# A change to a kernel

A Trainium2 kernel in raw Bass. Each change is traced through the code before it is run; then its result is given, and at the end why.

## The inputs

The reference program's inputs, by name, type and shape:

~~~text
x: float32 [64, 32, 512]
ctx_1024: float32 [64, 257, 512]
mask_Bx1x1xS2_fk0: float32 [64, 1, 1, 257]
L0_xattn_Wq: float32 [512, 512]
L0_xattn_bq: float32 [512]
L0_xattn_Wk: float32 [512, 512]
L0_xattn_bk: float32 [512]
L0_xattn_Wv: float32 [512, 512]
L0_xattn_bv: float32 [512]
L0_xattn_Wo: float32 [512, 512]
L0_xattn_bo: float32 [512]
L0_attn_in_proj_w: float32 [512, 2048]
L0_attn_conv_w: float32 [1024, 1, 4]
L0_attn_conv_b: float32 [1024]
L0_attn_x_proj_w: float32 [1024, 33]
L0_attn_dt_w: float32 [1024]
L0_attn_dt_b: float32 [1024]
L0_attn_A_log: float32 [1024, 16]
L0_attn_D: float32 [1024]
L0_attn_out_proj_w: float32 [1024, 512]
L0_ffn_w1: float32 [2048, 512]
L0_ffn_b1: float32 [2048]
L0_ffn_w2: float32 [512, 2048]
L0_ffn_b2: float32 [512]
~~~

## The kernel

This version passes the check below. Parts that the changes do not touch are left out, as marked.

~~~python
from contextlib import ExitStack
import concourse.bass as bass
import numpy as np
from concourse import mybir
P = 128
ALU = mybir.AluOpType
ACT = mybir.ActivationFunctionType
AX = mybir.AxisListType
F32 = mybir.dt.float32
BF16 = mybir.dt.bfloat16
RMAX = bass.bass_isa.ReduceOp.max
B, S, D = 64, 32, 512
KEYS = 257
H, DEPTH = 16, 32
DI, NS, TAPS = 1024, 16, 4
FF = 2048
DC, IC, FC = D // P, DI // P, FF // P
# ... lines 18 to 28 left out
def wait(engine, semaphore, value):
    if isinstance(value, int) and value <= 0:
        return
    engine.wait_ge(semaphore, value)
def perceiver_kernel(nc, x, ctx_kv, mask, Wq, bq, Wk, bk, Wv, bv, Wo, bo, Win, conv_w, conv_b, Wx,
                     dt_w, dt_b, A_log, Dskip, Wout, w1, b1, w2, b2, ident_f, ident_b, out):
    x_rows = x.rearrange("b s d -> (b s) d")
    out_rows = out.rearrange("b s d -> (b s) d")
    mask_rows = mask.rearrange("b x y k -> (b x y) k")
    bias_dram = nc.dram_tensor("bias_dram", [B, D], F32, kind="Internal").ap()
    bcd_dram = nc.dram_tensor("bcd_dram", [2 * NS + 1, P], F32, kind="Internal").ap()
# ... lines 40 to 44 left out
    with ExitStack() as ctx:
        def sem(name):
            return ctx.enter_context(nc.semaphore(name))
        bank = [ctx.enter_context(nc.psum_tensor(f"bank{i}", [P, 512], F32)) for i in range(8)]
        def keep(name, shape, dt=F32):
            return ctx.enter_context(nc.sbuf_tensor(name, shape, dt))
        idf = keep("idf", [P, P])
# ... lines 52 to 65 left out
        wx_sb = sb("wx_sb", [P, IC, 2 * NS + 1])
# ... lines 67 to 71 left out
        A_sb = sb("A_sb", [P, IC, NS])
# ... lines 73 to 81 left out
        bcd = sb("bcd", [2 * NS + 1, P])
        before_rows = taken[0]
        BC = sb("BC", [P, 2 * NS + 1, P])
# ... lines 85 to 105 left out
        dA = sb("dA", [P, 2, NS * BT, S])
        hb = sb("hb", [P, 2, NS, P])
# ... lines 108 to 170 left out
        k_copied = sem("k_copied")
# ... lines 172 to 193 left out
        ln_rstd = [sem(f"ln_rstd{i}") for i in range(3)]
        ln_done = [sem(f"ln_done{i}") for i in range(3)]
        xn2T_psum = sem("xn2T_psum")
        xn2T_copied = sem("xn2T_copied")
        in_psum = sem("in_psum")
        xpad_ready = sem("xpad_ready")
        xpad_zeroed = sem("xpad_zeroed")
        zs_ready = sem("zs_ready")
        tap_done = sem("tap_done")
        conv_done = sem("conv_done")
        xs_ready = sem("xs_ready")
# ... lines 205 to 218 stand in the diff
        y_ready = sem("y_ready")
        out_psum = sem("out_psum")
        x2_ready = sem("x2_ready")
        x1_kept = sem("x1_kept")
        x2_stored = sem("x2_stored")
        max_step = sem("max_step")
        xn3T_psum = sem("xn3T_psum")
        xn3T_copied = sem("xn3T_copied")
        xn3_stored = sem("xn3_stored")
        wf_loaded = [sem(f"wf_loaded{i}") for i in range(4)]
        w_max = sem("w_max")
# ... lines 230 to 245 left out
        hq_ready = sem("hq_ready")
        y_psum = sem("y_psum")
        row_step = sem("row_step")
        row_prep = sem("row_prep")
        xb_ready = sem("xb_ready")
        b1_loaded = sem("b1_loaded")
        f_scaled = sem("f_scaled")
        fmax_step = sem("fmax_step")
        o_ready = sem("o_ready")
        x2_loaded = [sem(f"x2_loaded{q}") for q in range(4)]
        out_stored = [sem("out_stored0"), sem("out_stored1")]
# ... lines 257 to 271 stand in the diff
        def schedule(part, engine):
            part.load_context(0)
            part.kv_transpose(0, 0)
            part.load_context(1)
            part.kv_values(0, 0)
            part.kv_values(0, 1)
            part.kv_keys(0, None, None, None, None, False)
            part.keys_copy(0, 0)
# ... lines 280 to 285 stand in the diff
            part.q_spread(0)
            def interval(ta, tm, to, more):
                here, front, back = ta is not None, tm is not None, to is not None
                for b in range(BT):
                    following = here and (b < BT - 1 or more)
                    g = ta * BT + b if here else None
                    keys = DC * (g + 2) if following else 0
                    def place(name):
                        if back:
                            part.decays(to, FINISH_DECAYS.get((b, name), ()))
                            part.scans(to, FINISH.get((b, name), ()))
                        if front:
                            part.decays(tm, BEGIN_DECAYS.get((b, name), ()))
                            part.scans(tm, BEGIN.get((b, name), ()))
                        if not front and not back:
# ... lines 301 to 306 stand in the diff
                    if here:
                        part.scores(g, ta, b, to)
                    if following:
                        part.kv_transpose(g + 1, ta + 2 if b == BT - 1 else 0)
                        if not isinstance(g, int) or g + 2 < B:
# ... lines 312 to 323 stand in the diff
                    place("m")
                    if b == 2 and front:
                        part.rows_load(tm, 0)
                        part.mamba_steps(tm)
                    if b == 2 and here and more:
                        part.ln_q_rows(ta + 1)
                    if b == 3 and back:
                        part.out_rows(to)
                    if b == 3 and here and more:
                        part.q_product(ta + 1)
                        part.q_spread(ta + 1)
                    if following:
                        part.kv_keys(g + 1, b, ta, tm, to, more)
                        part.keys_copy(g + 1, 0)
                    if here:
                        part.normalise(g)
                    if b == 0 and front:
                        part.mamba_rows(tm)
# ... lines 342 to 344 left out
                    if b == 0 and front:
                        part.mamba_transpose(tm, keys)
                    if b == 0 and here:
                        part.transpose_p(g)
                    if b == 0 and front:
                        part.mamba_in(tm, keys)
                    place("t")
                    if b == 0 and front:
                        part.mamba_pad(tm)
                        if not here:
                            part.weights_transpose(0)
                    if b == 2 and front:
                        part.mamba_softplus(tm)
                        part.mamba_gate(tm, keys)
                    place("b")
                    if b > 0 and here:
                        part.transpose_p(g)
                    if b == 0 and front:
                        part.mamba_taps(tm)
                    if b == 1 and front:
                        part.mamba_silu(tm)
                        if not here:
                            part.weights_transpose(1)
                    place("p")
                    if b == 3 and front:
                        part.mamba_skip(tm)
                    if b == 2 and front:
                        part.rows_load(tm, 1)
# ... lines 373 to 378 stand in the diff
                        part.mamba_gated(to)
                    if b == 2 and front:
                        part.mamba_dt(tm)
                    if here:
                        part.weigh_values(g, ta, b)
                    if b == 2 and here and not front:
                        part.bias_table()
                    place("w")
                    if b == 2 and back:
                        part.mamba_out(to)
                    if following:
                        part.kv_values(g + 1, 1)
                    if b == 2 and here and more:
                        part.q_transpose(ta + 1)
                    if b == 2 and front:
                        part.gate_silu(tm)
                    place("d")
                    if b == 1 and front:
                        part.mamba_bcd(tm, keys)
                    if b == 2 and back and not front:
                        part.ffn_prefetch()
                    if b == 2 and back:
                        part.out_sum(to)
                        part.out_norm(to)
                    place("e")
                    if b == 3 and front:
                        part.mamba_keep(tm)
                    if b == 3 and back:
                        part.out_transpose(to, keys)
                    if b == 3 and here:
                        part.wo_product(ta, keys)
# ... lines 410 to 414 left out
            interval(NT - 1, NT - 2, NT - 3, False)
            interval(None, NT - 1, NT - 2, False)
            interval(None, None, NT - 1, False)
        class Part:
            def load_context(self, g): pass
            def weights_prepare(self, b, name): pass
            def weights_load(self): pass
            def weights_transpose(self, i): pass
            def kv_transpose(self, g, rows): pass
            def kv_keys(self, g, b, ta, tm, to, more): pass
            def keys_copy(self, g, j): pass
# ... lines 426 to 431 stand in the diff
            def q_spread(self, t): pass
            def residual(self, t): pass
            def load_bias(self, t): pass
            def bias_table(self): pass
            def scores(self, g, t, b, to): pass
            def softmax(self, g): pass
            def normalise(self, g): pass
            def transpose_p(self, g): pass
            def weigh_values(self, g, t, b): pass
            def wo_product(self, t, keys): pass
            def x1_write(self, t): pass
            def mamba_norm(self, t): pass
            def mamba_rows(self, t): pass
            def mamba_transpose(self, t, keys): pass
            def mamba_in(self, t, keys): pass
            def mamba_pad(self, t): pass
            def mamba_taps(self, t): pass
            def mamba_conv(self, t): pass
            def mamba_silu(self, t): pass
            def mamba_gate(self, t, keys): pass
            def gate_silu(self, t): pass
# ... lines 453 to 458 stand in the diff
            def mamba_skip(self, t): pass
            def decays(self, t, halves): pass
            def scans(self, t, steps): pass
            def mamba_gated(self, t): pass
# ... lines 463 to 469 stand in the diff
            return bass.ds(t * P, P)
        def wT_in(n):
            return bank[2 + n % 4][:, 0:256].bitcast(BF16).rearrange("p (k q) -> p k q", k=4)
        def wT_out(n):
            if n < FC:
                return w1qT[:, :, n * P:(n + 1) * P]
            j, q = (n - FC) // 4, (n - FC) % 4
            return w2qT[:, 4 * q:4 * (q + 1), j * P:(j + 1) * P]
        def weight_piece(w, i):
            if i < 2:
                return w[0][FF // 2 * i:FF // 2 * (i + 1), :].rearrange("(i p) d -> p i d", p=P)
# ... lines 481 to 487 left out
        def tiles(n):
            return min(n, NT) if isinstance(n, int) else n
        def whole(c):
            return c == IC - 1
        def apart(engine):
            engine.sem_inc(passed, 1)
        KV_DMAS, EARLY_DMAS, OTHER_DMAS = 13, 3, 8
        @block.sync
        def _(sp):
            with nc.allow_non_contiguous_dma(reason="small vectors, once"):
                sp.dma_start(idf[:], ident_f).then_inc(kv_loaded, 16)
# ... lines 499 to 508 left out
            class Loads(Part):
                def load_context(self, g):
# ... lines 511 to 514 left out
                    sp.dma_start(maskb[:], mask_rows[g].partition_broadcast(P)).then_inc(mask_loaded, 16)
# ... lines 516 to 520 left out
                def load_bias(self, t):
                    if isinstance(t, int) and t == 0:
                        return
                    if isinstance(t, int) and t == 1:
                        sp.wait_ge(x1_ready, 1)
                    sp.wait_ge(xbo_ready, t)
                    self.bias_rows_load(t)
                def bias_rows_load(self, t):
                    for i in range(BT):
                        row = bias_dram[bass.ds(t * BT + i, 1), :].broadcast_to([S, D])
                        sp.dma_start(bo_sb[i * S:(i + 1) * S, :], row).then_inc(bias_loaded, 16)
                def load_x(self, t):
                    wait(sp, xbo_ready, t)
                    wait(sp, ln_done[0], t)
                    sp.dma_start(x_sb[:], x_rows[tile_rows(t), :]).then_inc(x_loaded, 16)
                    if isinstance(t, int) and t == 0:
                        rest_of_setup()
# ... lines 538 to 550 stand in the diff
                    apart(sp)
                    sp.dma_start(BC[:, NS * i:NS * (i + 1), :], bcd_dram[NS * i:NS * (i + 1)].partition_broadcast(P)
                                 ).then_inc(bc_loaded[i], 16)
                def out_sum(self, t):
                    sp.wait_ge(x2_ready, t + 1)
                    apart(sp)
                    sp.dma_start(x2_dram[tile_rows(t), :], x2[:]).then_inc(x2_stored, 16)
                def out_transpose(self, t, keys):
                    sp.wait_ge(xn3T_copied, t + 1)
                    apart(sp)
                    sp.dma_start(xn3_dram[:, :, tile_rows(t)], xn3T[:]).then_inc(xn3_stored, 16)
# ... lines 562 to 573 left out
                def weights_load(self):
                    sp.wait_ge(wo_psum, NT)
                    sp.wait_ge(x1_ready, NT)
                    for i in range(4):
                        sp.wait_ge(wq_stored[i], 16)
                    sp.dma_start(w1q, w1q_dram.rearrange("(i p) d -> p i d", p=P)).then_inc(wq_loaded[0], 16)
                    sp.dma_start(w2q, w2q_dram.rearrange("(j p) f -> p j f", p=P)).then_inc(wq_loaded[1], 16)
                    with nc.allow_non_contiguous_dma(reason="small vectors, once"):
                        sp.dma_start(fs[:, 0, :], b1.rearrange("(i p) -> p i", p=P)).then_inc(b1_loaded, 16)
                        sp.dma_start(sw2_dram.rearrange("o (j p) -> p (o j)", p=P), fs[:, 3, 0:DC]
                                     ).then_inc(sw2_stored, 16)
# ... lines 585 to 590 left out
            def rest_of_setup():
                sp.dma_start(wstage[1][:, DC * D:].rearrange("p (c n) -> p c n", n=D),
                             Wq.rearrange("(c p) n -> p c n", p=P)).then_inc(early_loaded, 16)
                sp.dma_start(bo_sb[:], bo.partition_broadcast(P)).then_inc(early_loaded, 16)
# ... lines 595 to 615 left out
            sp.dma_start(srow, sw2_dram[0].partition_broadcast(P)).then_inc(sw2_loaded, 16)
            sp.dma_start(brow, b2.partition_broadcast(P)).then_inc(sw2_loaded, 16)
            for q in range(4):
                sp.dma_start(x2r[:, q, :], x2_dram[tile_rows(q), :]).then_inc(x2_loaded[q], 16)
            def store_rows(j, q):
                sp.wait_ge(o_ready, j + 3)
                sp.dma_start(out_rows[tile_rows(j), :], orow[:, q % 2, :]).then_inc(out_stored[q % 2], 16)
# ... lines 623 to 631 left out
        def _(pe):
            pe.wait_ge(kv_loaded, 16 * KV_DMAS)
            pe.wait_ge(last_rows, 16)
            for c in range(DC):
                last = pe.transpose(bank[0][:, c * B:(c + 1) * B], ln_out[0:B, c * P:(c + 1) * P], idf[0:B, 0:B])
# ... lines 637 to 645 left out
            class Products(Part):
                def kv_transpose(self, g, rows):
                    wait(pe, v_copied, 2 * g)
                    wait(pe, xnT_copied, 1 if isinstance(g, int) and g == 1 else rows)
                    pe.wait_ge(ctx_loaded, 16 * (g + 1))
                    for i in range(2):
                        for c in (2 * i, 2 * i + 1):
                            for h in range(2):
                                at = (c % 2) * KF + h * P
                                last = pe.transpose(bank[i][:, at:at + P], ctx_sb[:, h, c * P:(c + 1) * P], idf[:])
                        last.then_inc(ctxT_psum, 1)
                def kv_keys(self, g, b, ta, tm, to, more):
                    wait(pe, k_copied, DC * g)
                    for j in range(2):
                        if b == 0 and j == 0 and to is not None:
                            wait(pe, xn3T_copied, to)
                        if b == 0 and j == 1:
                            wait(pe, x1_ready, ta)
                        if b == 1 and tm is not None:
# ... lines 665 to 670 stand in the diff
                            pe.wait_ge(q_ready, ta + 2)
                        for m in (2 * j, 2 * j + 1):
                            for c in range(DC):
                                if m == 0:
                                    pe.wait_ge(ctxT_copied, DC * g + c + 1)
                                last = pe.matmul(bank[6 + j][:, (m % 2) * KF:(m % 2 + 1) * KF],
                                                 wk_sb[:, c, m * P:(m + 1) * P], ctxT[:, c, :],
                                                 start=(c == 0), stop=(c == DC - 1))
                        last.then_inc(k_psum, 1)
                def kv_values(self, g, h):
                    pe.wait_ge(ctxT_copied, DC * (g + 1))
# ... lines 682 to 685 left out
                def scores(self, g, t, b, to):
                    if b == 0:
                        pe.wait_ge(q_ready, t + 1)
                    pe.wait_ge(k_copied, DC * (g + 1))
                    if isinstance(g, int) and g == 0:
                        pe.wait_ge(kcol_ready, 1)
                    if isinstance(g, int) and g == 3:
                        pe.wait_ge(bias_ready, 1)
                    wait(pe, o_copied, HC * g)
                    if b == 3 and to is not None:
                        pe.wait_ge(x2_ready, to + 1)
                    apart(pe)
# ... lines 698 to 704 left out
                def transpose_p(self, g):
                    for h in range(2):
                        for m in range(DC):
                            pe.wait_ge(p_ready, DC * g + m + 1)
                            last = pe.transpose(bank[2 + h][:, m * P:(m + 1) * P], Pr[:, m, h * P:(h + 1) * P], idf[:])
# ... lines 710 to 725 left out
                def wo_product(self, t, keys):
                    pe.wait_ge(o_copied, HC * BT * (t + 1))
                    wait(pe, k_copied, keys)
# ... lines 729 to 731 left out
                def q_transpose(self, t):
                    pe.wait_ge(ln_done[0], t + 1)
                    pe.wait_ge(v_copied, 1 if isinstance(t, int) and t == 0 else 2 * BT * t - 1)
                    for c in range(DC):
                        last = pe.transpose(bank[0][:, c * P:(c + 1) * P], ln_out[:, c * P:(c + 1) * P], idf[:])
                    last.then_inc(xnT_psum, 1)
                def q_product(self, t):
                    if isinstance(t, int) and t == 0:
                        pe.wait_ge(k_copied, DC)
                        pe.wait_ge(wq_scaled, DC + 1)
                    if not (isinstance(t, int) and t < 2):
# ... lines 743 to 749 left out
                def mamba_transpose(self, t, keys):
                    if isinstance(t, int) and t == 0:
                        pe.wait_ge(w_loaded, 16 * OTHER_DMAS)
                    pe.wait_ge(ln_done[1], t + 1)
                    wait(pe, k_copied, keys - DC // 2)
                    if not (isinstance(t, int) and t < 2):
                        pe.wait_ge(xn3T_copied, t - 1)
                    for c in range(DC):
                        last = pe.transpose(bank[6][:, c * P:(c + 1) * P], ln_out[:, c * P:(c + 1) * P], idf[:])
# ... lines 759 to 764 left out
                                             xn2T[:, c, :], start=(c == 0), stop=(c == DC - 1))
                    last.then_inc(in_psum, 1)
                def mamba_in(self, t, keys):
                    pe.wait_ge(xn2T_copied, t + 1)
                    self.in_product(0)
                    wait(pe, k_copied, keys)
                    wait(pe, x1_ready, t + 1)
                    self.in_product(1)
                def mamba_gate(self, t, keys):
                    wait(pe, k_copied, keys - DC // 2)
                    pe.wait_ge(bcd_copied, t + 1)
# ... lines 776 to 781 stand in the diff
                    wait(pe, k_copied, keys)
                    pe.wait_ge(xpad_ready, 2 * (t + 1))
                    for c in range(IC):
# ... lines 785 to 790 stand in the diff
                        pe.wait_ge(wT_copied, 2 * FC)
                    for c in range(IC):
                        last = pe.matmul(bank[5][:], zs[:, c, :], wout_sb[:, c, :], start=(c == 0), stop=(c == IC - 1))
                    last.then_inc(out_psum, 1)
                def weights_transpose(self, i):
                    pe.wait_ge(wq_loaded[i], 16)
                    if i == 0:
                        pe.wait_ge(x1_ready, NT)
                    for n in range(FC * i, FC * (i + 1)):
                        if n >= 4:
                            pe.wait_ge(wT_copied, n - 3)
# ... lines 802 to 806 left out
                def out_transpose(self, t, keys):
                    pe.wait_ge(ln_done[2], t + 1)
                    wait(pe, k_copied, keys)
                    pe.wait_ge(zs_ready, 2 * NT if isinstance(t, int) and t == NT - 1 else 2 * (t + 2))
                    for c in range(DC):
                        last = pe.transpose(bank[6][:, c * P:(c + 1) * P], ln_out[:, c * P:(c + 1) * P], idf[:])
# ... lines 813 to 832 left out
        def _(act):
            act.wait_ge(kv_loaded, 16 * KV_DMAS)
            for c in range(DC):
                act.copy(grouped(wk_sb, c), ungrouped(0, c)).then_inc(wk_grouped, 1)
            act.wait_ge(setup_pool, 2)
            class Functions(Part):
                def weights_transpose(self, i):
                    act.wait_ge(x1_ready, NT)
                    for n in range(FC * i, FC * (i + 1)):
                        act.wait_ge(wT_psum, n + 1)
                        act.copy(wT_out(n), wT_in(n)).then_inc(wT_copied, 1)
                def kv_transpose(self, g, rows):
                    wait(act, k_psum, 2 * g)
                    wait(act, v_psum, 2 * g)
                    if isinstance(g, int) and g == 0:
# ... lines 848 to 853 left out
                def keys_copy(self, g, j):
                    wait(act, qk_psum, DC * g)
                    act.wait_ge(k_psum, 2 * g + j + 1)
                    for m in (2 * j, 2 * j + 1):
                        act.activation(KT[:, m, 0:KF], bank[6 + j][:, (m % 2) * KF:(m % 2 + 1) * KF],
                                       ACT.Identity, bias=bqkv[:, 1, m:m + 1]).then_inc(k_copied, 1)
                def kv_values(self, g, h):
                    wait(act, o_psum, g)
                    act.wait_ge(v_psum, 2 * g + h + 1)
                    act.copy(V[:, h, :], bank[h][:]).then_inc(v_copied, 1)
                def ln_q(self, t):
                    if isinstance(t, int) and t == 0:
                        act.wait_ge(early_loaded, 16 * EARLY_DMAS)
                        act.activation(A_sb[:], A_sb[:], ACT.Exp).then_inc(setup_act, 1)
                def q_transpose(self, t):
                    act.wait_ge(xnT_psum, t + 1)
                    wait(act, q_psum, t)
                    act.copy(xnT[:].rearrange("p c q -> p (c q)"), bank[0][:]).then_inc(xnT_copied, 1)
# ... lines 872 to 883 left out
                def mamba_rows(self, t):
                    if isinstance(t, int) and t == 0:
# ... lines 886 to 889 left out
                def out_rows(self, t):
                    wait(act, xnT_psum, tiles(t + 4))
                    wait(act, xn2T_psum, tiles(t + 2))
                    wait(act, xn3T_psum, t)
                    self.layernorm_rows(2, t, x2[:])
# ... lines 895 to 905 left out
                def weigh_values(self, g, t, b):
# ... lines 907 to 909 left out
                    for j in range(HC):
                        rows = slice(j * DEPTH, (j + 1) * DEPTH)
                        act.copy(oT[rows, :, b * S:(b + 1) * S],
                                 bank[4][rows, :].rearrange("p (m q) -> p m q", m=DC)[:, :, j * S:(j + 1) * S]
                                 ).then_inc(o_copied, 1)
                def transpose_p(self, g):
                    act.wait_ge(pt_psum, 2 * g + 1)
                    act.copy(PT[:, 0].rearrange("p m q -> p (m q)"), bank[2][:]).then_inc(pt_copied, 1)
                    act.wait_ge(pt_psum, 2 * g + 2)
                    act.copy(PT[:, 1].rearrange("p m q -> p (m q)"), bank[3][:]).then_inc(pt1_copied, 1)
                def mamba_transpose(self, t, keys):
                    if isinstance(t, int) and t == 0:
# ... lines 922 to 924 left out
                    act.copy(xn2T[:].rearrange("p c q -> p (c q)"), bank[6][:]).then_inc(xn2T_copied, 1)
                def mamba_pad(self, t):
                    wait(act, dt_step, 10 * t)
                    for q in range(2):
                        act.wait_ge(in_psum, 4 * t + q + 1)
                        act.copy(xpad[:, 16 * q:16 * (q + 1), TAPS - 1:],
                                 bank[6 + q][:].rearrange("p (e s) -> p e s", s=S)).then_inc(xpad_ready, 1)
                def mamba_taps(self, t):
                    if isinstance(t, int) and t == 0:
                        act.wait_ge(w_quantised, 8)
                    wait(act, u_ready, 2 * t)
                    wait(act, bcd_psum, t)
                    act.wait_ge(xpad_ready, 2 * t + 2)
                    for c in range(IC):
                        act.activation(xs[:, c, :].rearrange("p (b s) -> p b s", s=S),
                                       xpad[:, c * BT:(c + 1) * BT, TAPS - 1:], ACT.Identity,
                                       scale=convw[:, c, TAPS - 1:TAPS], bias=chan[:, 0, c:c + 1]
                                       ).then_inc(tap_done, 1)
                def mamba_silu(self, t):
                    act.wait_ge(conv_done, (TAPS - 1) * IC * (t + 1))
                    act.activation(xs[:], xs[:], ACT.Silu).then_inc(xs_ready, 1)
                    act.preload_act_table_set("natural_log_exp_and_others")
# ... lines 947 to 953 stand in the diff
                        act.wait_ge(in_psum, 4 * t + i + 3)
                        act.activation(zs[:, 4 * i:4 * (i + 1), :].rearrange("p e q -> p (e q)"), bank[6 + i][:],
                                       ACT.Silu).then_inc(zs_ready, 1)
                    act.preload_act_table_set("natural_log_exp_and_others")
                def mamba_softplus(self, t):
                    act.wait_ge(dt_step, 10 * t + 8)
                    act.activation(soft_tmp, dt[:], ACT.Abs).then_inc(dt_act, 1)
                    act.wait_ge(dt_act, 4 * t + 1)
                    act.activation(soft_tmp, soft_tmp, ACT.Exp, scale=-1.0).then_inc(dt_act, 1)
                    act.wait_ge(dt_act, 4 * t + 2)
                    for half in (slice(0, IC // 2), slice(IC // 2, IC)):
# ... lines 965 to 971 left out
                def decays(self, t, halves):
                    first = isinstance(t, int) and t == 0
                    for c, half in halves:
                        if half == 0:
                            act.wait_ge(dt_step, 10 * t + (9 if c < IC // 2 else 10))
# ... lines 977 to 980 left out
                        for n in range(NS // 2 * half, NS // 2 * (half + 1)):
# ... lines 982 to 987 left out
                def out_transpose(self, t, keys):
                    act.wait_ge(xn3T_psum, t + 1)
                    if not (isinstance(t, int) and t == 0):
                        act.wait_ge(xn3_stored, 16 * t)
                    act.copy(xn3T[:].rearrange("p c q -> p (c q)"), bank[6][:]).then_inc(xn3T_copied, 1)
# ... lines 993 to 1010 left out
        def _(pool):
# ... lines 1012 to 1014 left out
            def rstd(i, t):
                pool.wait_ge(ln_stat[i], 2 * (t + 1))
                wait(pool, ln_done[i], t)
                apart(pool)
                pool.tensor_scalar(stats[:, i, 8:9], stats[:, i, 7:8], LN_EPS, None, ALU.add).then_inc(ln_rstd[i], 1)
                pool.wait_ge(ln_rstd[i], 3 * t + 1)
                pool.tensor_tensor(stats[:, i, 9:10], stats[:, i, 8:9], consts[:, 0:1], ALU.pow).then_inc(ln_rstd[i], 1)
                pool.wait_ge(ln_rstd[i], 3 * t + 2)
                apart(pool)
                pool.tensor_scalar(stats[:, i, 10:11], stats[:, i, 6:7], stats[:, i, 9:10], -1.0, ALU.mult, ALU.mult
                                   ).then_inc(ln_rstd[i], 1)
            class Side(Part):
                def kv_keys(self, g, b, ta, tm, to, more):
                    wait(pool, scored, DC * g)
# ... lines 1029 to 1035 stand in the diff
                    wait(pool, x1_ready, t)
                    if isinstance(t, int) and t == 0:
                        pool.tensor_copy(xbo[:], x_sb[:]).then_inc(xbo_ready, 1)
                    else:
                        pool.wait_ge(bias_loaded, 16 * BT * (t + 1))
                        apart(pool)
                        pool.tensor_tensor(xbo[:], x_sb[:], bo_sb[:], ALU.add).then_inc(xbo_ready, 1)
                def mamba_norm(self, t):
                    rstd(1, t)
                def scans(self, t, steps):
                    for k in steps:
                        c, op = CHAIN[k]
                        if op == 2 and not whole(c):
# ... lines 1049 to 1060 stand in the diff
                    apart(pool)
                    pool.tensor_scalar(xmax[:, 1:2], stats[:, 2, 11:12], stats[:, 2, 9:10], stats[:, 2, 10:11],
                                       ALU.mult, ALU.add).then_inc(max_step, 1)
                def mamba_keep(self, t):
                    if isinstance(t, int) and t == 0:
                        pool.wait_ge(bias_stored, 16)
                    wait(pool, x2_stored, 16 * t)
                    wait(pool, ln_done[2], t)
                    pool.wait_ge(x1_ready, t + 1)
                    apart(pool)
                    pool.tensor_copy(x2[:], x1[:]).then_inc(x1_kept, 1)
# ... lines 1072 to 1082 left out
        def _(dve):
# ... lines 1084 to 1092 left out
            dve.tensor_tensor(last_vT, bank[2][:, 0:DC * B].rearrange("p (m b) -> p m b", b=B),
                              bqkv[:, 2, :].unsqueeze(2).broadcast_to([P, DC, B]), ALU.add).then_inc(last_vT_ready, 1)
            def layernorm_statistics(i, t, rows):
# ... lines 1096 to 1098 left out
                apart(dve)
# ... lines 1100 to 1105 left out
            class Elementwise(Part):
# ... lines 1107 to 1144 left out
                def ln_q(self, t):
                    dve.wait_ge(x_loaded, 16 * (t + 1))
                    layernorm_statistics(0, t, x_sb[:])
                def ln_q_rows(self, t):
                    if isinstance(t, int) and t == 0:
# ... lines 1150 to 1158 left out
                def score_pass(self, g, m):
                    dve.wait_ge(qk_psum, DC * g + m + 1)
                    apart(dve)
                    dve.tensor_tensor_reduce(Pr[:, m, :], bank[2 + m][:, 0:KEYS], maskn[:], 1.0, HIGHEST,
                                             ALU.add, ALU.min, soft[:, 0, m:m + 1]).then_inc(scored, 1)
                def scores(self, g, t, b, to):
                    wait(dve, pt_psum, 2 * g)
                    dve.wait_ge(mask_scaled, g + 1)
                    apart(dve)
# ... lines 1168 to 1172 left out
                def x1_write(self, t):
# ... lines 1174 to 1177 left out
                    if isinstance(t, int) and t == 0:
# ... lines 1179 to 1188 left out
                def mamba_norm(self, t):
                    dve.wait_ge(x1_ready, t + 1)
                    if isinstance(t, int) and t == 0:
                        dve.wait_ge(bias_stored, 16)
                        dve.wait_ge(w_loaded, 16 * OTHER_DMAS)
                    layernorm_statistics(1, t, x1[:])
                def mamba_conv(self, t):
                    dve.wait_ge(xpad_zeroed, t + 1)
                    for half in range(2):
                        for k in range(1, TAPS):
                            for c in range(4 * half, 4 * half + 4):
                                acc = xs[:, c, :].rearrange("p (b s) -> p b s", s=S)
                                src = xpad[:, c * BT:(c + 1) * BT, TAPS - 1 - k:TAPS - 1 - k + S]
                                tap = convw[:, c, TAPS - 1 - k:TAPS - k]
                                if k == 1:
                                    dve.wait_ge(tap_done, IC * t + c + 1)
                                else:
# ... lines 1206 to 1212 stand in the diff
                                          ALU.mult, ALU.add).then_inc(dt_step, 1)
                def mamba_dt(self, t):
                    for i, half in enumerate((slice(0, IC // 2), slice(IC // 2, IC))):
                        dve.wait_ge(dt_act, 4 * t + 3 + i)
                        dve.scalar_tensor_tensor(dt[:, half, :], dt[:, half, :], 0.0, soft_tmp[:, half, :],
                                                 ALU.max, ALU.add).then_inc(dt_step, 1)
                    for i, half in enumerate((slice(0, IC // 2), slice(IC // 2, IC))):
                        dve.wait_ge(dt_step, 10 * t + 9 + i)
                        dve.wait_ge(xs_ready, t + 1)
                        dve.tensor_tensor(u[:, half, :], dt[:, half, :], xs[:, half, :], ALU.mult).then_inc(u_ready, 1)
                def scans(self, t, steps):
                    for k in steps:
                        c, op = CHAIN[k]
                        tile = hb[:, c % 2]
                        flat = tile.rearrange("p n q -> p (n q)")
                        if op == 0:
                            if c == 0:
                                dve.wait_ge(u_ready, 2 * (t + 1))
                                dve.wait_ge(bc_loaded[0], 16 * (t + 1))
                                if isinstance(t, int) and t == 0:
# ... lines 1233 to 1235 left out
                            elif not (isinstance(t, int) and t == 0):
                                dve.wait_ge(scan_step, 4 * IC * (t - 1) + DONE[IC - 2 + c, 3])
                            ins = dve.tensor_tensor(tile, u[:, c, :].unsqueeze(1).broadcast_to([P, NS, P]),
                                                    BC[:, 0:NS, :], ALU.mult)
                        elif op == 1:
                            dve.wait_ge(scan_step, 4 * IC * t + DONE[c, 0])
                            dve.wait_ge(dA_ready, IC * t + c + 1)
                            ins = dve.tensor_tensor_scan(flat, dA[:, c % 2].rearrange("p n s -> p (n s)"), flat, 0.0,
                                                         ALU.mult, ALU.add)
                        elif op == 2:
                            dve.wait_ge(scan_step, 4 * IC * t + DONE[c, 1])
                            if c == 0:
                                dve.wait_ge(bc_loaded[1], 16 * (t + 1))
                            ins = dve.tensor_tensor(tile, tile, BC[:, NS:2 * NS, :], ALU.mult)
# ... lines 1250 to 1256 stand in the diff
                                dve.tensor_tensor(tile[:, 0:n, :], tile[:, 0:n, :], tile[:, n:2 * n, :], ALU.add
                                                  ).then_inc(sum_step, 1)
                                done += 1
                                dve.wait_ge(sum_step, done)
                                n //= 2
                            ins = dve.tensor_tensor(u[:, c, :], tile[:, 0, :], tile[:, 1, :], ALU.add)
                        ins.then_inc(scan_step, 1)
                def mamba_gated(self, t):
                    dve.wait_ge(scan_step, 4 * IC * (t + 1))
                    dve.wait_ge(xsD_ready, t + 1)
                    dve.tensor_tensor(u[:], u[:], xD[:], ALU.add).then_inc(y_step, 1)
                    dve.wait_ge(y_step, t + 1)
                    dve.wait_ge(zs_ready, 2 * (t + 1))
                    dve.tensor_tensor(zs[:], u[:], zs[:], ALU.mult).then_inc(y_ready, 1)
                def out_sum(self, t):
                    dve.wait_ge(out_psum, t + 1)
                    dve.wait_ge(x1_kept, t + 1)
                    wait(dve, max_step, 2 * t)
                    apart(dve)
                    dve.tensor_tensor_reduce(x2[:], bank[5][:], x2[:], 1.0, LOWEST, ALU.add, ALU.max,
                                             stats[:, 2, 11:12]).then_inc(x2_ready, 1)
# ... lines 1278 to 1284 stand in the diff
            dve.wait_ge(max_step, 2 * NT)
            dve.wait_ge(b1_loaded, 16)
            dve.wait_ge(fpool, 1)
            step(dve.tensor_scalar(fg[:, 1:2], fg[:, 0:1], Q_EPS, 1.0 / 255.0, ALU.max, ALU.mult))
            step(dve.reciprocal(fg[:, 2:3], fg[:, 1:2]))
            step(dve.tensor_scalar(fs[:, 5, :], fs[:, 1, :], fg[:, 1:2], None, ALU.mult))
            step(dve.reciprocal(fs[:, 6, :], fs[:, 5, :]))
            step(dve.tensor_tensor(fs[:, 7, :], fs[:, 0, :], fs[:, 6, :], ALU.mult))
            step(dve.tensor_scalar(fs[:, 7, :], fs[:, 7, :], ROUND, ROUND, ALU.add, ALU.subtract))
            dve.tensor_tensor(fs[:, 7, :], fs[:, 7, :], fs[:, 5, :], ALU.mult).then_inc(f_scaled, 1)
            def quantise_block(i):
# ... lines 1296 to 1374 left out
~~~

## The check

Each version is built for the chip and then run in the instruction-level simulator with its race detector on. The run must end, and the outputs must be finite and agree with the reference within bounds. A version can fail by a data race, a semaphore race, a deadlock, NaN or inf, wrong values, a read of memory that it has not written, or a refusal by the build. The simulator fills memory that was never written with NaN and refuses most reads of bytes that still belong to an earlier tile.

## Change 1, to the kernel above

~~~diff
--- before.py
+++ after.py
@@ -205,14 +205,15 @@
         bcd_psum = sem("bcd_psum")
         bcd_copied = sem("bcd_copied")
         bcd_stored = sem("bcd_stored")
-        dtrow_loaded = sem("dtrow_loaded")
+        dtrow_psum = sem("dtrow_psum")
+        dtrow_copied = sem("dtrow_copied")
         bc_loaded = [sem("b_loaded"), sem("c_loaded")]
         dt_step = sem("dt_step")
         dt_act = sem("dt_act")
         u_ready = sem("u_ready")
         dA_ready = sem("dA_ready")
         scan_step = sem("scan_step")
-        hb_added = sem("hb_added")
+        hb_added = [sem("hb_added0"), sem("hb_added1")]
         sum_step = sem("sum_step")
         xsD_ready = sem("xsD_ready")
         y_step = sem("y_step")
@@ -257,15 +258,15 @@
         block = ctx.enter_context(nc.Block())
         CHAIN = [(0, 0), (0, 1), (0, 2)]
         for c in range(1, IC):
-            CHAIN += [(c, 0), (c, 1), (c - 1, 3), (c, 2)]
+            CHAIN += [(c, 0), (c, 1), (c, 2), (c - 1, 3)]
         CHAIN.append((IC - 1, 3))
         DONE = {step: k + 1 for k, step in enumerate(CHAIN)}
-        FINISH = {(0, "a"): range(14, 15), (0, "b"): range(15, 16), (0, "c"): range(16, 20), (0, "e"): range(20, 22),
-                  (1, "a"): range(22, 23), (1, "b"): range(23, 24), (1, "c"): range(24, 26), (1, "d"): range(26, 27),
-                  (2, "a"): range(27, 28), (2, "b"): range(28, 31), (2, "c"): range(31, 32)}
+        FINISH = {(0, "a"): range(13, 14), (0, "b"): range(14, 16), (0, "c"): range(16, 20), (0, "e"): range(20, 21),
+                  (1, "a"): range(21, 22), (1, "b"): range(22, 24), (1, "c"): range(24, 26), (1, "d"): range(26, 28),
+                  (1, "e"): range(28, 29), (2, "a"): range(29, 30), (2, "b"): range(30, 32)}
         BEGIN = {(2, "w"): range(0, 1), (2, "d"): range(1, 2), (2, "e"): range(2, 3), (3, "a"): range(3, 4),
-                 (3, "b"): range(4, 6), (3, "c"): range(6, 8), (3, "d"): range(8, 10), (3, "e"): range(10, 14)}
-        FINISH_DECAYS = {(0, "m"): ((4, 1),), (0, "t"): ((5, 0), (5, 1)), (0, "w"): ((6, 0),), (1, "m"): ((6, 1),),
+                 (3, "b"): range(4, 6), (3, "c"): range(6, 8), (3, "d"): range(8, 10), (3, "e"): range(10, 13)}
+        FINISH_DECAYS = {(0, "a"): ((4, 1),), (0, "t"): ((5, 0), (5, 1)), (0, "w"): ((6, 0),), (1, "m"): ((6, 1),),
                          (1, "w"): ((7, 0),), (1, "d"): ((7, 1),)}
         BEGIN_DECAYS = {(2, "p"): ((0, 0), (0, 1)), (2, "w"): ((1, 0), (1, 1)), (3, "m"): ((2, 0),), (3, "p"): ((2, 1),),
                         (3, "w"): ((3, 0), (3, 1)), (3, "e"): ((4, 0),)}
@@ -280,6 +281,7 @@
             part.keys_copy(0, 1)
             part.load_x(0)
             part.ln_q(0)
+            part.ln_q_rstd(0)
             part.ln_q_rows(0)
             part.q_transpose(0)
             part.q_product(0)
@@ -301,6 +303,7 @@
                             part.weights_prepare(b, name)
                     if b == 0 and front:
                         part.x1_write(tm)
+                        part.mamba_norm(tm)
                     if b == 0 and here:
                         part.load_bias(ta)
                         part.residual(ta)
@@ -312,12 +315,16 @@
                             part.load_context(g + 2)
                     if b == 0 and here and more:
                         part.load_x(ta + 1)
-                    if b == 0 and front:
-                        part.mamba_norm(tm)
-                        if not here:
-                            part.weights_load()
+                    if b == 0 and front and not here:
+                        part.weights_load()
+                    if b == 2 and front:
+                        part.dt_row(tm, keys)
                     if b == 1 and here and more:
                         part.ln_q(ta + 1)
+                    if b == 2 and here and more:
+                        part.ln_q_rstd(ta + 1)
+                    if b == 3 and back:
+                        part.out_rstd(to)
                     place("a")
                     if here:
                         part.softmax(g)
@@ -373,6 +380,8 @@
                     if following:
                         part.kv_values(g + 1, 0)
                     place("c")
+                    if b == 3 and back:
+                        part.out_max(to)
                     if b == 0 and front:
                         part.mamba_conv(tm)
                     if b == 2 and back:
@@ -426,6 +435,7 @@
             def kv_values(self, g, h): pass
             def load_x(self, t): pass
             def ln_q(self, t): pass
+            def ln_q_rstd(self, t): pass
             def ln_q_rows(self, t): pass
             def q_transpose(self, t): pass
             def q_product(self, t): pass
@@ -453,6 +463,7 @@
             def mamba_bcd(self, t, keys): pass
             def rows_load(self, t, i): pass
             def mamba_keep(self, t): pass
+            def dt_row(self, t, keys): pass
             def mamba_steps(self, t): pass
             def mamba_softplus(self, t): pass
             def mamba_dt(self, t): pass
@@ -463,7 +474,9 @@
             def mamba_out(self, t): pass
             def out_sum(self, t): pass
             def out_norm(self, t): pass
+            def out_rstd(self, t): pass
             def out_rows(self, t): pass
+            def out_max(self, t): pass
             def out_transpose(self, t, keys): pass
             def ffn_prefetch(self): pass
         def tile_rows(t):
@@ -538,13 +551,9 @@
                 def mamba_bcd(self, t, keys):
                     for i in range(2):
                         wait(sp, bc_loaded[i], 16 * t)
-                    wait(sp, dtrow_loaded, 16 * t)
                     sp.wait_ge(bcd_copied, t + 1)
                     sp.dma_start(bcd_dram, bcd[:]).then_inc(bcd_stored, 16)
                     sp.wait_ge(bcd_stored, 16 * (t + 1))
-                    apart(sp)
-                    wait(sp, dt_step, 10 * t)
-                    sp.dma_start(BC[:, 2 * NS, :], bcd_dram[2 * NS].partition_broadcast(P)).then_inc(dtrow_loaded, 16)
                 def rows_load(self, t, i):
                     if not (isinstance(t, int) and t == 0):
                         sp.wait_ge(scan_step, 4 * IC * (t - 1) + DONE[IC - 1, 2 * i])
@@ -665,6 +674,8 @@
                             pe.wait_ge(xpad_ready, 2 * tm + j + 1)
                         if b == 2 and j == 0 and tm is not None:
                             pe.wait_ge(bcd_copied, tm + 1)
+                        if b == 2 and j == 1 and tm is not None:
+                            pe.wait_ge(dtrow_copied, tm + 1)
                         if b == 3 and tm is not None:
                             pe.wait_ge(zs_ready, 2 * tm + j + 1)
                         if b == 3 and j == 1 and more:
@@ -776,6 +787,7 @@
                     self.in_product(2)
                     wait(pe, k_copied, keys)
                     pe.wait_ge(xpad_ready, 2 * (t + 1))
+                    pe.wait_ge(dtrow_copied, t + 1)
                     self.in_product(3)
                 def mamba_bcd(self, t, keys):
                     pe.wait_ge(xs_ready, t + 1)
@@ -785,6 +797,11 @@
                         last = pe.matmul(bank[6][0:2 * NS + 1, 0:P], wx_sb[:, c, :], xs[:, c, :],
                                          start=(c == 0), stop=(c == IC - 1))
                     last.then_inc(bcd_psum, 1)
+                def dt_row(self, t, keys):
+                    pe.wait_ge(bcd_copied, t + 1)
+                    wait(pe, k_copied, keys - DC if not isinstance(keys, int) or keys else 0)
+                    pe.matmul(bank[7][:, 0:P], idf[0:2 * NS + 1, 2 * NS:2 * NS + 1].broadcast_to([2 * NS + 1, P]), bcd[:],
+                              start=True, stop=True).then_inc(dtrow_psum, 1)
                 def mamba_out(self, t):
                     pe.wait_ge(y_ready, t + 1)
                     if isinstance(t, int) and t == NT - 2:
@@ -947,7 +964,12 @@
                 def mamba_bcd(self, t, keys):
                     act.wait_ge(bcd_psum, t + 1)
                     wait(act, bcd_stored, 16 * t)
+                    wait(act, dtrow_psum, t)
                     act.copy(bcd[:], bank[6][0:2 * NS + 1, 0:P]).then_inc(bcd_copied, 1)
+                def dt_row(self, t, keys):
+                    act.wait_ge(dtrow_psum, t + 1)
+                    wait(act, dt_step, 10 * t)
+                    act.copy(BC[:, 2 * NS, :], bank[7][:, 0:P]).then_inc(dtrow_copied, 1)
                 def gate_silu(self, t):
                     wait(act, out_psum, t)
                     for i in range(2):
@@ -1029,7 +1051,7 @@
                     pool.wait_ge(mask_loaded, 16 * (g + 1))
                     apart(pool)
                     pool.tensor_scalar(maskn[:], maskb[:], -NEG, 1.0, ALU.mult, ALU.mult).then_inc(mask_scaled, 1)
-                def ln_q(self, t):
+                def ln_q_rstd(self, t):
                     rstd(0, t)
                 def residual(self, t):
                     pool.wait_ge(x_loaded, 16 * (t + 1))
@@ -1049,12 +1071,12 @@
                             pool.wait_ge(scan_step, 4 * IC * t + k + 1)
                             apart(pool)
                             pool.dma_start(hb[:, c % 2, 0:NS // 2, :], hb[:, c % 2, NS // 2:NS, :], accum_op=ALU.add
-                                           ).then_inc(hb_added, 16)
+                                           ).then_inc(hb_added[c % 2], 16)
                 def mamba_pad(self, t):
                     wait(pool, dt_step, 10 * t)
                     apart(pool)
                     pool.memset(xpad[:, :, 0:TAPS - 1], 0.0).then_inc(xpad_zeroed, 1)
-                def out_norm(self, t):
+                def out_rstd(self, t):
                     rstd(2, t)
                     pool.wait_ge(ln_rstd[2], 3 * t + 3)
                     wait(pool, max_step, 2 * t)
@@ -1206,7 +1228,7 @@
                                     dve.wait_ge(conv_done, (TAPS - 1) * (IC * t + 4 * half) + 4 * (k - 2) + c % 4 + 1)
                                 dve.scalar_tensor_tensor(acc, src, tap, acc, ALU.mult, ALU.add).then_inc(conv_done, 1)
                 def mamba_steps(self, t):
-                    dve.wait_ge(dtrow_loaded, 16 * (t + 1))
+                    dve.wait_ge(dtrow_copied, t + 1)
                     wait(dve, dA_ready, IC * t)
                     for c in range(IC):
                         dve.tensor_scalar(dt[:, c, :], BC[:, 2 * NS, :], chan[:, 1, c:c + 1], chan[:, 2, c:c + 1],
@@ -1250,7 +1272,7 @@
                         else:
                             dve.wait_ge(scan_step, 4 * IC * t + DONE[c, 2])
                             if not whole(c):
-                                dve.wait_ge(hb_added, 16 * ((IC - 1) * t + c + 1))
+                                dve.wait_ge(hb_added[c % 2], 16 * ((IC // 2 - c % 2) * t + c // 2 + 1))
                             n = NS // 2 if whole(c) else NS // 4
                             done = (2 * IC + 1) * t + 2 * c
                             while n > 1:
@@ -1278,7 +1300,7 @@
                 def out_norm(self, t):
                     dve.wait_ge(x2_ready, t + 1)
                     layernorm_statistics(2, t, x2[:])
-                def out_rows(self, t):
+                def out_max(self, t):
                     dve.wait_ge(max_step, 2 * t + 1)
                     dve.tensor_tensor(xmax[:, 0:1], xmax[:, 0:1], xmax[:, 1:2], ALU.max).then_inc(max_step, 1)
             schedule(Elementwise(), dve)
~~~

### Trace

1. Hunks in order.
- Semaphores: `dtrow_loaded` becomes `dtrow_psum` and `dtrow_copied`; `hb_added` becomes a pair.
- `CHAIN` swaps `(c, 2)` and `(c - 1, 3)`; `FINISH`, `BEGIN` and one `FINISH_DECAYS` key move.
- Schedule: `ln_q_rstd`, `out_rstd`, `out_max` and `dt_row` are new places; `mamba_norm` moves right after `x1_write`; stubs are added.
- SP: the DMA of BC row 32 goes, with its waits on `dtrow_loaded` and `dt_step`.
- PE: `dt_row` writes bank 7; `kv_keys` (b 2, j 1) and `mamba_gate` wait on `dtrow_copied`.
- ACT: `mamba_bcd` waits on `dtrow_psum`; `dt_row` copies bank 7 into BC row 32.
- Pool: `rstd(0)` and `rstd(2)` move; the accumulate DMA signals `hb_added[c % 2]`.
- DVE: `mamba_steps` and op 3 change their waits; the max step moves to `out_max`.

2. Chain positions. k=0,1,2 are (0,0),(0,1),(0,2). For c≥1, k=4c-1, 4c, 4c+1 are ops 0,1,2 of c, and k=4c+2 is (c-1,3). For c=7 these are 27, 28, 29 and 30=(6,3); 31=(7,3). BEGIN covers 0; 1; 2; 3; 4-5; 6-7; 8-9; 10-12. FINISH covers 13; 14-15; 16-19; 20; 21; 22-23; 24-25; 26-27; 28; 29; 30-31. All 32 positions appear once, in order.

3. Does any tile of `hb` get reused too early? (c,0) at k=4c-1 overwrites the tile of c-2, whose op 3 is at k=4(c-1)+2=4c-2, directly before it. For c=0 and 1 at t>0 the waits are DONE[6,3]=31 and DONE[7,3]=32 of the previous tile. The lines for c≥2 (1233 to 1235) are left out; program order is still right, and a wait written through `DONE` would follow the new order. The old order also placed (c-2,3) before (c,0).

4. Accumulate DMA. After (c,2), Pool waits for `4 * IC * t + k + 1`, which is DONE[c,2], then adds the upper half of tile c%2 into the lower half. DVE then runs (c-1,3) on the other tile, (c+1,0) to (c+1,2) there too, and (c,3) last. Can two DMAs share one semaphore in flight? DMA c+2 is issued after (c+2,2), k=4c+9, while (c,3) at 4c+6 has already waited for DMA c in full. So each parity has one at a time. Counts: parity 0 takes c=0,2,4,6, four per tile; parity 1 takes 1,3,5, three per tile; c=7 is whole. The wait is 16*((4-c%2)t+c//2+1): at t=0, c=6 it is 64; c=5 is 48; at t=1, c=0 is 80, c=1 is 64. These match. The Trainium skill's page on DMA warns that two DMAs in flight on one semaphore can meet a wait early; the split avoids exactly that, since c-1 and c now overlap.

5. `sum_step`: two increments for each of c=0..6 and three for c=7, 17 per tile, equal to 2*IC+1. The op 3 order is still c=0..7, so base 2c holds.

6. Decays. (4,0) at (3,"e") and (4,1) at (0,"a") precede (4,1) of the chain, k=16 at (0,"c"). (5,*) at (0,"t") precede k=20 at (0,"e"). (6,1) at (1,"m") precedes k=24 at (1,"c"); (7,1) at (1,"d") precedes k=28 at (1,"e"). In BEGIN, (1,1) is k=4 at (3,"b"), with its decays at (2,"w"); (2,1) is k=8 at (3,"d"), decays at (3,"p"); (3,1) is k=12 at (3,"e"), decays at (3,"w"). Ops 0 and 1 keep their old k, so a reuse wait on `dA` through op 1 is unmoved. No cycle between ACT and DVE appears.

7. `rows_load`: i=0 waits for DONE[7,0]=28, the last reader of the B rows; i=1 for DONE[7,2]=30, the last reader of the C rows. k=27 is at (1,"d") and k=29 at (2,"a"), both before their loads at b 2. `mamba_gated` needs 32 and sits after (2,"b").

8. The new matmul. The stationary operand is `idf[0:33, 32:33]` broadcast to [33,128], moving is `bcd[:]` [33,128], output [128,128] fp32, 512 bytes of bank 7. The result is the sum over k of idf[k,32]*bcd[k,q], which is bcd[32,q] on all partitions: the same row the DMA broadcast gave. Both operands start at partition 0 and are fp32. The step of 0 runs along the free dimension, so dim 0 remains the partition step. The Trainium skill does not say that a stationary operand with step 0 is refused.

9. Who holds bank 7 when `dt_row` starts at b 2? With g=4ta+2, keys is DC*(g+2), so the wait is `k_copied` ≥ DC*(g+1): all keys of context g, computed at b 1, have been copied. `in_product(1)` was read by ACT in `mamba_pad`, and `bcd_copied` t+1 comes through `xs_ready`, the taps and `xpad_ready` 2t+2. In the interval with no `here`, keys is the integer 0, the conditional gives 0 and the wait is skipped; the bcd chain still orders the in-product. The last `in_product(3)` of tile t-1 was waited through `zs_ready` in `kv_keys` at b 3 or `out_transpose`.

10. Who writes bank 7 after it? `kv_keys` at b 2, j=1 waits for `dtrow_copied` tm+1; `in_product(3)` waits for t+1 as well. Both follow `dt_row` on PE, and where `here` is false the gate's wait remains.

11. bcd and BC reuse. ACT's next bcd copy waits for `bcd_stored` 16t and `dtrow_psum` t, so both readers are done. The BC row 32 write waits for `dt_step` 10t, past the eight reads of the earlier tile; `mamba_steps` waits for `dtrow_copied` t+1. SP no longer reads bcd_dram row 32 by itself; the two BC loads remain guarded by `bc_loaded`. Row 32 is disjoint from rows 0..31. Whether BC shares bytes with setup buffers is in left-out lines; ACT has passed `w_quantised` in `mamba_taps` by then.

12. Can `dt_row` deadlock? PE needs `bcd_copied`, from ACT at (1,"d"), fed by PE's own earlier `mamba_bcd`. ACT's `dt_row` needs PE's `dt_row`, which needs keys copied earlier on ACT. `scores` at b 2 already waited for that same value. No back edge.

13. Moved rstd. `ln_q` statistics are at b 1, Pool's rstd at b 2 before "a", rows at b 2 after "m". The prologue keeps rstd between statistics and rows. `out_norm` is at b 2 on DVE, `out_rstd` at b 3 before "a", ACT's `out_rows` after "m", `out_max` after "c". `max_step` goes 2t+1 by Pool, 2t+2 by DVE; `out_sum` waits 2t before it rewrites `stats[:, 2, 11:12]`. The last interval has back set, so both run for NT-1 and 2*NT is reached.

14. `mamba_norm` earlier: DVE waits for x1_ready t+1, written by the preceding `x1_write`, and for `bias_stored` at t=0, whose `bias_table` place is an interval earlier (its store line is left out). Pool's rstd(1) now precedes `residual(ta)`; DVE's `x1_write(tm)` needs only the previous residual, so nothing loops.

15. Weighing. No printed line gives a fault. The riskiest new access is PE's write into bank 7 in `dt_row`; it is closed before by the `keys - DC` wait and `bcd_copied`, and after by `pe.wait_ge(dtrow_copied, tm + 1)` and the gate's wait. Leftover doubt lies in hidden waits and the broadcast stationary operand. The forecast is a pass.

Verdict before the run: it passes the check (chance of passing: 84 in 100).

### Result

The version passed the check. It also gave the right result on a Trainium2 chip.

## Why change 1 passed

A near version failed with a semaphore race:

~~~text
SemaphoreRace: Pool (I-6072) increments semaphore 179:hb_added from 16 to 32 and is not ordered after DVE (I-6843)'s wait for it >= 16, which can be met by Pool (I-6065) (incremented it to 16) and also by this update: on hardware the wait may pass after either.
~~~

From that version to this one:

~~~diff
--- before.py
+++ after.py
@@ -214,5 +214,5 @@
         dA_ready = sem("dA_ready")
         scan_step = sem("scan_step")
-        hb_added = sem("hb_added")
+        hb_added = [sem("hb_added0"), sem("hb_added1")]
         sum_step = sem("sum_step")
         xsD_ready = sem("xsD_ready")
@@ -1072,5 +1072,5 @@
                             apart(pool)
                             pool.dma_start(hb[:, c % 2, 0:NS // 2, :], hb[:, c % 2, NS // 2:NS, :], accum_op=ALU.add
-                                           ).then_inc(hb_added, 16)
+                                           ).then_inc(hb_added[c % 2], 16)
                 def mamba_pad(self, t):
                     wait(pool, dt_step, 10 * t)
@@ -1273,5 +1273,5 @@
                             dve.wait_ge(scan_step, 4 * IC * t + DONE[c, 2])
                             if not whole(c):
-                                dve.wait_ge(hb_added, 16 * ((IC - 1) * t + c + 1))
+                                dve.wait_ge(hb_added[c % 2], 16 * ((IC // 2 - c % 2) * t + c // 2 + 1))
                             n = NS // 2 if whole(c) else NS // 4
                             done = (2 * IC + 1) * t + 2 * c
~~~

The weakest place is the swap in `CHAIN += [(c, 0), (c, 1), (c, 2), (c - 1, 3)]`. Pool issues the accumulate DMA of c after `(c, 2)`, but DVE waits for the DMA of c-1 only in the later `(c - 1, 3)`, so two can be in flight.

With one `hb_added`, DVE's wait for c=0, t=0 is 16·(7·0+0+1) = 16, and c=1 raises 16 to 32, ordered neither after that wait nor after the increment of c=0 that it counts. That is the message's pair: Pool I-6065 and I-6072 against DVE I-6843 (c values likely; the message names none).

`hb_added[c % 2]` prevents it. On one parity the next DMA, c+2, follows `(c + 2, 2)` at k=4c+9, after `(c, 3)` at k=4c+6 has waited. Parity 0 takes four increments per tile and parity 1 three, as `IC // 2 - c % 2` counts.

The kernel before the change needed one semaphore only, because `(c - 1, 3)` stood before `(c, 2)`.

The rule comes from the message, and the Trainium skill's DMA page agrees: two in-flight DMAs sharing a semaphore can fill each other's count, so a wait may pass before the data lands. The near version on a chip: not run.

The trace in hindsight. The forecast was right. Step 4 decided it: it found that the DMAs of c-1 and c now overlap, and its 64, 48, 80 and 64 recount correctly. Step 15 ranked bank 7 as the riskiest access, although the near run broke at the semaphore of step 4.

Steps resting on left-out lines include 3 (the waits for c≥2), 6 (ACT's reuse waits on `dA`), 9 and 10 (the banks that `wo_product` and `q_product` write are not printed), 11 (bytes shared with setup buffers), and 14, where "needs only the previous residual" is a guess because most of DVE's `x1_write` is not printed. The simulator pass shows that none of these hides a fault the simulator reports. The right result on the chip supports the step-0 stationary operand doubted in step 8.

To carry over. When a reordering moves the wait for one DMA behind the issue of the next, count the DMAs in flight per semaphore; if two can overlap and a wait counts only one of them, check that each has its own semaphore and that each wait's count matches the increments of its own semaphore.
